# First raw-Bass DLRM tower: one-hot and gathered lookups, per-sample Gram products, DRAM-scratch pair re-layout and a three-layer MLP on hand-placed semaphores

A Trainium2 kernel in raw Bass, reviewed for correctness before it was run.

## The reference

~~~python
import numpy as np
import jax
import jax.numpy as jnp
def _softmax(x, axis=-1):
    return jax.nn.softmax(x, axis=axis)
def _gelu(x):
    return jax.nn.gelu(x, approximate=True)
def _silu(x):
    return jax.nn.silu(x)
def _sigmoid(x):
    return jax.nn.sigmoid(x)
def _layernorm(x, axis=-1, eps=1e-05):
    m = jnp.mean(x, axis=axis, keepdims=True)
    v = jnp.var(x, axis=axis, keepdims=True)
    return (x - m) / jnp.sqrt(v + eps)
def _scatter_add(tgt, idx, src, axis=0):
    return tgt.at[idx].add(src)
def _segment_sum(src, seg, n):
    return jax.ops.segment_sum(src, seg, n)
kernel_name = 'mk_dlrm_tower_d1_rec_r8_0c508f'
def setup_inputs(seed: int=0):
    np.random.seed(seed)
    _w = jnp.asarray
    def _rec_inputs():
        import jax
        import jax.numpy as jnp
        _tk = jax.random.key(seed)
        ids = jnp.stack([jax.random.randint(jax.random.fold_in(_tk, 200 + f), (2048,), 0, v, jnp.int32) for f, v in enumerate([12500, 12500, 1250, 1000, 125000, 1000, 1000, 1000, 1250, 1250, 12500, 12500, 12500, 1250, 12500, 1250, 1250, 1000, 1000, 1250, 1250, 1000, 12500, 1000, 12500, 1250])], axis=1)
        tbl_0 = 0.05 * jax.random.normal(jax.random.fold_in(_tk, 500 + 0), (12500, 128), jnp.float32)
        tbl_1 = 0.05 * jax.random.normal(jax.random.fold_in(_tk, 500 + 1), (12500, 128), jnp.float32)
        tbl_2 = 0.05 * jax.random.normal(jax.random.fold_in(_tk, 500 + 2), (1250, 128), jnp.float32)
        tbl_3 = 0.05 * jax.random.normal(jax.random.fold_in(_tk, 500 + 3), (1000, 128), jnp.float32)
        tbl_4 = 0.05 * jax.random.normal(jax.random.fold_in(_tk, 500 + 4), (125000, 128), jnp.float32)
        tbl_5 = 0.05 * jax.random.normal(jax.random.fold_in(_tk, 500 + 5), (1000, 128), jnp.float32)
        tbl_6 = 0.05 * jax.random.normal(jax.random.fold_in(_tk, 500 + 6), (1000, 128), jnp.float32)
        tbl_7 = 0.05 * jax.random.normal(jax.random.fold_in(_tk, 500 + 7), (1000, 128), jnp.float32)
        tbl_8 = 0.05 * jax.random.normal(jax.random.fold_in(_tk, 500 + 8), (1250, 128), jnp.float32)
        tbl_9 = 0.05 * jax.random.normal(jax.random.fold_in(_tk, 500 + 9), (1250, 128), jnp.float32)
        tbl_10 = 0.05 * jax.random.normal(jax.random.fold_in(_tk, 500 + 10), (12500, 128), jnp.float32)
        tbl_11 = 0.05 * jax.random.normal(jax.random.fold_in(_tk, 500 + 11), (12500, 128), jnp.float32)
        tbl_12 = 0.05 * jax.random.normal(jax.random.fold_in(_tk, 500 + 12), (12500, 128), jnp.float32)
        tbl_13 = 0.05 * jax.random.normal(jax.random.fold_in(_tk, 500 + 13), (1250, 128), jnp.float32)
        tbl_14 = 0.05 * jax.random.normal(jax.random.fold_in(_tk, 500 + 14), (12500, 128), jnp.float32)
        tbl_15 = 0.05 * jax.random.normal(jax.random.fold_in(_tk, 500 + 15), (1250, 128), jnp.float32)
        tbl_16 = 0.05 * jax.random.normal(jax.random.fold_in(_tk, 500 + 16), (1250, 128), jnp.float32)
        tbl_17 = 0.05 * jax.random.normal(jax.random.fold_in(_tk, 500 + 17), (1000, 128), jnp.float32)
        tbl_18 = 0.05 * jax.random.normal(jax.random.fold_in(_tk, 500 + 18), (1000, 128), jnp.float32)
        tbl_19 = 0.05 * jax.random.normal(jax.random.fold_in(_tk, 500 + 19), (1250, 128), jnp.float32)
        tbl_20 = 0.05 * jax.random.normal(jax.random.fold_in(_tk, 500 + 20), (1250, 128), jnp.float32)
        tbl_21 = 0.05 * jax.random.normal(jax.random.fold_in(_tk, 500 + 21), (1000, 128), jnp.float32)
        tbl_22 = 0.05 * jax.random.normal(jax.random.fold_in(_tk, 500 + 22), (12500, 128), jnp.float32)
        tbl_23 = 0.05 * jax.random.normal(jax.random.fold_in(_tk, 500 + 23), (1000, 128), jnp.float32)
        tbl_24 = 0.05 * jax.random.normal(jax.random.fold_in(_tk, 500 + 24), (12500, 128), jnp.float32)
        tbl_25 = 0.05 * jax.random.normal(jax.random.fold_in(_tk, 500 + 25), (1250, 128), jnp.float32)
        _rk = jax.random.fold_in(_tk, 7)
        r_dense_features = -0.000520686 + 1.00062 * jax.random.normal(jax.random.fold_in(_rk, 101), (2048, 128), jnp.float32)
        W_top1 = 0.0405887 * jax.random.normal(jax.random.fold_in(_tk, 801), (607, 512), jnp.float32)
        W_top2 = 0.0441942 * jax.random.normal(jax.random.fold_in(_tk, 802), (512, 256), jnp.float32)
        W_top3 = 0.0625 * jax.random.normal(jax.random.fold_in(_tk, 803), (256, 1), jnp.float32)
        b_top1 = jnp.zeros((512,), jnp.float32)
        b_top2 = jnp.zeros((256,), jnp.float32)
        return (r_dense_features, ids, tbl_0, tbl_1, tbl_2, tbl_3, tbl_4, tbl_5, tbl_6, tbl_7, tbl_8, tbl_9, tbl_10, tbl_11, tbl_12, tbl_13, tbl_14, tbl_15, tbl_16, tbl_17, tbl_18, tbl_19, tbl_20, tbl_21, tbl_22, tbl_23, tbl_24, tbl_25, W_top1, b_top1, W_top2, b_top2, W_top3)
    r_dense_features, ids, tbl_0, tbl_1, tbl_2, tbl_3, tbl_4, tbl_5, tbl_6, tbl_7, tbl_8, tbl_9, tbl_10, tbl_11, tbl_12, tbl_13, tbl_14, tbl_15, tbl_16, tbl_17, tbl_18, tbl_19, tbl_20, tbl_21, tbl_22, tbl_23, tbl_24, tbl_25, W_top1, b_top1, W_top2, b_top2, W_top3 = _rec_inputs()
    def _L0_rec_setup():
        import jax, jax.numpy as jnp
        import numpy as np
        F = 26
        N = F + 1
        _TRIU_I, _TRIU_J = np.triu_indices(N, k=1)
        key = jax.random.key(seed)
        k1, k2 = jax.random.split(key)
        B, D = (2048, 128)
        dense_features = jax.random.normal(k1, (B, D), dtype=jnp.float32)
        sparse_features = jax.random.normal(k2, (B, F, D), dtype=jnp.float32)
        return {'dense_features': dense_features, 'sparse_features': sparse_features}
    _L0_rec_all = _L0_rec_setup()
    _L0_rec_in = {k: v for k, v in _L0_rec_all.items() if k in ()}
    del _L0_rec_all
    return {'r_dense_features': r_dense_features, 'ids': ids, 'tbl_0': tbl_0, 'tbl_1': tbl_1, 'tbl_2': tbl_2, 'tbl_3': tbl_3, 'tbl_4': tbl_4, 'tbl_5': tbl_5, 'tbl_6': tbl_6, 'tbl_7': tbl_7, 'tbl_8': tbl_8, 'tbl_9': tbl_9, 'tbl_10': tbl_10, 'tbl_11': tbl_11, 'tbl_12': tbl_12, 'tbl_13': tbl_13, 'tbl_14': tbl_14, 'tbl_15': tbl_15, 'tbl_16': tbl_16, 'tbl_17': tbl_17, 'tbl_18': tbl_18, 'tbl_19': tbl_19, 'tbl_20': tbl_20, 'tbl_21': tbl_21, 'tbl_22': tbl_22, 'tbl_23': tbl_23, 'tbl_24': tbl_24, 'tbl_25': tbl_25, 'W_top1': W_top1, 'b_top1': b_top1, 'W_top2': W_top2, 'b_top2': b_top2, 'W_top3': W_top3}
def reference(r_dense_features, ids, tbl_0, tbl_1, tbl_2, tbl_3, tbl_4, tbl_5, tbl_6, tbl_7, tbl_8, tbl_9, tbl_10, tbl_11, tbl_12, tbl_13, tbl_14, tbl_15, tbl_16, tbl_17, tbl_18, tbl_19, tbl_20, tbl_21, tbl_22, tbl_23, tbl_24, tbl_25, W_top1, b_top1, W_top2, b_top2, W_top3):
    import jax
    import jax.numpy as jnp
    def _L0_rec_ref(dense_features, sparse_features):
        import jax, jax.numpy as jnp
        import numpy as np
        F = 26
        N = F + 1
        _TRIU_I, _TRIU_J = np.triu_indices(N, k=1)
        combined = jnp.concatenate([dense_features[:, None, :], sparse_features], axis=1)
        interactions = jnp.einsum('bnd,bmd->bnm', combined, combined)
        interactions_flat = interactions[:, _TRIU_I, _TRIU_J]
        return jnp.concatenate([dense_features, interactions_flat], axis=1)
    e = jnp.stack([tbl_0[ids[:, 0]], tbl_1[ids[:, 1]], tbl_2[ids[:, 2]], tbl_3[ids[:, 3]], tbl_4[ids[:, 4]], tbl_5[ids[:, 5]], tbl_6[ids[:, 6]], tbl_7[ids[:, 7]], tbl_8[ids[:, 8]], tbl_9[ids[:, 9]], tbl_10[ids[:, 10]], tbl_11[ids[:, 11]], tbl_12[ids[:, 12]], tbl_13[ids[:, 13]], tbl_14[ids[:, 14]], tbl_15[ids[:, 15]], tbl_16[ids[:, 16]], tbl_17[ids[:, 17]], tbl_18[ids[:, 18]], tbl_19[ids[:, 19]], tbl_20[ids[:, 20]], tbl_21[ids[:, 21]], tbl_22[ids[:, 22]], tbl_23[ids[:, 23]], tbl_24[ids[:, 24]], tbl_25[ids[:, 25]]], axis=1)
    z = _L0_rec_ref(r_dense_features, e)
    z = z.reshape(z.shape[0], -1)
    h = jnp.concatenate([z, r_dense_features], axis=1)
    h = jnp.maximum(h @ W_top1 + b_top1, 0.0)
    h = jnp.maximum(h @ W_top2 + b_top2, 0.0)
    y = h @ W_top3
    return y
_drawn_inputs = setup_inputs
def setup_inputs(seed=0):
    import zlib
    import numpy as np
    out = dict(_drawn_inputs(seed))
    spreads = {'b_top1': (0.0, 0.1), 'b_top2': (0.0, 0.1)}
    factors = {}
    for name, (base, spread) in spreads.items():
        noise = np.random.default_rng([zlib.crc32(name.encode()), seed]).standard_normal(out[name].shape)
        drawn = base * np.exp(spread * noise) if base else spread * noise
        out[name] = jnp.asarray(drawn.astype(out[name].dtype))
    for name, factor in factors.items():
        out[name] = (out[name] * factor).astype(out[name].dtype)
    return out
~~~

## The kernel

A first version; none has passed the check yet.

The kernel computes the whole tower over 8 macros of 256 samples, with all five engines programmed directly and synchronised by counting semaphores. The eight 1000-row tables stay in SBUF as high and low float32r halves and are looked up by one-hot matmuls; the other 18 tables are gathered by indirect DMA and transposed on TensorE. Per-sample 27×27 Gram matrices are computed in four 32-partition column strips. They pass through a DRAM scratch whose row pitch is read back one longer (40 written, 41 read), so that the 351 distinct pairs land on partitions for layer 1. The MLP of one macro is interleaved with the lookups and transposes of the next.

~~~python
from contextlib import ExitStack
import concourse.bass as bass
import numpy as np
from concourse import mybir
BATCH, FIELDS, D = 2048, 26, 128
VOCABS = [12500, 12500, 1250, 1000, 125000, 1000, 1000, 1000, 1250, 1250, 12500, 12500, 12500,
          1250, 12500, 1250, 1250, 1000, 1000, 1250, 1250, 1000, 12500, 1000, 12500, 1250]
H1, H2 = 512, 256
P = 128
ONEHOT_TABLES = [f for f, v in enumerate(VOCABS) if v == 1000]
GATHER_TABLES = [f for f in range(FIELDS) if f not in ONEHOT_TABLES]
NO, NG = len(ONEHOT_TABLES), len(GATHER_TABLES)
VROWS = 125
CHUNKS = 1000 // VROWS
N = FIELDS + 1
NK = N // 2
SLOT_FEATURE = [1 + f for f in ONEHOT_TABLES] + [0] + [1 + f for f in GATHER_TABLES]
DENSE_SLOT = NO
ROWS_IN = 1 + NG
MC = 256
MACROS = BATCH // MC
TILES = 2
STRIPS = 4
SS = P // STRIPS
BANK_SAMPLES = 16
TR_GROUPS = [(g, min(4, ROWS_IN - g)) for g in range(0, ROWS_IN, 4)]
NTR = len(TR_GROUPS)
TR_ACT = len(TR_GROUPS[0::2])
TR_DVE = len(TR_GROUPS[1::2])
ICH = 9
PCH = ICH * NK
NPCH = N // ICH
WRAP = N + NK
M1, M2 = H1 // P, H2 // P
STAGES = 4
def build(nc, dense, ids_gather, ids_onehot, tables, w_dense, w_pairs, b1, w2, b2, w3, out):
    F32, F32R, I32 = mybir.dt.float32, mybir.dt.float32r, mybir.dt.int32
    ALU = mybir.AluOpType
    ACT = mybir.ActivationFunctionType
    ctx = ExitStack()
    with ctx:
        def sb(name, shape, dt=F32):
            return ctx.enter_context(nc.sbuf_tensor(name, shape, dt))
        def bank(name):
            return ctx.enter_context(nc.psum_tensor(name, [P, 512], F32))
        def sem(name):
            return ctx.enter_context(nc.semaphore(name))
        rows = [sb(f"rows{t}", [P, ROWS_IN, D]) for t in range(TILES)]
        idx = [sb(f"idx{t}", [P, NG], I32) for t in range(TILES)]
        ET = sb("ET", [P, MC, N])
        tab_hi = sb("tab_hi", [P, NO, CHUNKS, D], F32R)
        tab_lo = sb("tab_lo", [P, NO, CHUNKS, D], F32R)
        stage = [sb(f"stage{k}", [P, CHUNKS, D]) for k in range(STAGES)]
        onehot = [sb(f"onehot{k}", [P, CHUNKS, MC], F32R) for k in range(2)]
        ids_b = sb("ids_b", [P, NO, MC], I32)
        row_id = sb("row_id", [P, CHUNKS], I32)
        gram = sb("gram", [P, N, TILES * SS])
        pairs = sb("pairs", [P, NPCH, MC])
        denseT = sb("denseT", [P, MC])
        wd = sb("wd", [P, 2, H1])
        wp = sb("wp", [P, NPCH, H1])
        w2s = sb("w2s", [P, M1, H2])
        w3s = sb("w3s", [P, M2])
        b1s = sb("b1s", [P, M1])
        b2s = sb("b2s", [P, M2])
        h1 = sb("h1", [P, M1, MC])
        h2 = sb("h2", [P, M2, MC])
        y = sb("y", [1, MC])
        ident = sb("ident", [P, P])
        TR = [bank("tr_even"), bank("tr_odd")]
        OH = [bank("oh_a"), bank("oh_b")]
        GR = [bank("gr_a"), bank("gr_b")]
        ML = [bank("mlp_a"), bank("mlp_b")]
        scratch = nc.dram_tensor("gram_scratch", [N * (WRAP + 1), MC], F32, kind="Internal").ap()
        scratch_rows = scratch[0:N * WRAP, :].rearrange("(i j) c -> i j c", j=WRAP)
        scratch_pairs = scratch.rearrange("(i k) c -> i k c", k=WRAP + 1)
        ident_zero, ident_made, row_ids_made = sem("ident_zero"), sem("ident_made"), sem("row_ids_made")
        idx_loaded = [sem(f"idx_loaded{t}") for t in range(TILES)]
        dense_loaded = [sem(f"dense_loaded{t}") for t in range(TILES)]
        gathered = [sem(f"gathered{t}") for t in range(TILES)]
        tiles_begun = sem("tiles_begun")
        ids_loaded = sem("ids_loaded")
        table_loaded = [sem(f"table_loaded{k}") for k in range(STAGES)]
        weights_loaded, wd_summed = sem("weights_loaded"), sem("wd_summed")
        hi_made, lo_made = sem("hi_made"), sem("lo_made")
        gram_cleared = sem("gram_cleared")
        onehot_made = sem("onehot_made")
        looked_up = sem("looked_up")
        lookup_copied = sem("lookup_copied")
        transposed = sem("transposed")
        tr_copied_act, tr_copied_dve = sem("tr_copied_act"), sem("tr_copied_dve")
        gram_done, gram_copied = sem("gram_done"), sem("gram_copied")
        scratch_written = sem("scratch_written")
        pairs_loaded = sem("pairs_loaded")
        denseT_made = sem("denseT_made")
        l1_done, h1_made = sem("l1_done"), sem("h1_made")
        l2_done, h2_made = sem("l2_done"), sem("h2_made")
        y_done, y_copied = sem("y_done"), sem("y_copied")
        y_stored = sem("y_stored")
        block = ctx.enter_context(nc.Block())
        @block.sync
        def _(sp):
            def load_tile(tile, t):
                sp.dma_start(idx[t][:, :], ids_gather[tile, :, :]).then_inc(idx_loaded[t], 16)
                sp.dma_start(rows[t][:, 0, :], dense[tile, :, :]).then_inc(dense_loaded[t], 16)
            def load_ids(m):
                sp.dma_start(ids_b[:, :, :], ids_onehot[m, :, :].partition_broadcast(P)).then_inc(ids_loaded, 16)
            def gram_through_scratch(m):
                sp.wait_ge(gram_copied, 4 * m + 4)
                for g in range(STRIPS):
                    cols = slice(g * TILES * SS, (g + 1) * TILES * SS)
                    sp.dma_start(scratch_rows[:, 0:N, cols], gram[32 * g:32 * g + N, :, :]) \
                      .then_inc(scratch_written, 16)
                    sp.dma_start(scratch_rows[N - NK:N, N:WRAP, cols],
                                 gram[32 * g + N - NK:32 * g + N, 0:NK, :]).then_inc(scratch_written, 16)
                sp.wait_ge(scratch_written, 32 * STRIPS * (m + 1))
                for c in range(NPCH):
                    sp.dma_start(pairs[0:PCH, c, :], scratch_pairs[c * ICH:(c + 1) * ICH, 1:1 + NK, :]) \
                      .then_inc(pairs_loaded, 16)
            def store_y(m):
                sp.wait_ge(y_copied, m + 1)
                sp.dma_start(out[bass.ds(m, 1), :], y[0:1, :]) \
                  .then_inc(y_stored, 16)
            def next_tile(m, t):
                sp.wait_ge(transposed, 2 * NTR * m + NTR * (t + 1))
                load_tile((m + 1) * TILES + t, t)
            for t in range(TILES):
                load_tile(t, t)
            load_ids(0)
            for n in range(NO):
                k = n % STAGES
                if n >= STAGES:
                    sp.wait_ge(hi_made, n - STAGES + 1)
                    sp.wait_ge(lo_made, n - STAGES + 1)
                sp.dma_start(stage[k][0:VROWS, :, :], tables[ONEHOT_TABLES[n]].rearrange("(p q) d -> p q d", q=CHUNKS)) \
                  .then_inc(table_loaded[k], 16)
            for dst, src in ((wd, w_dense), (wp[0:PCH], w_pairs), (w2s, w2), (w3s, w3), (b1s, b1), (b2s, b2)):
                sp.dma_start(dst[:], src).then_inc(weights_loaded, 16)
            sp.wait_ge(onehot_made, NO)
            load_ids(1)
            next_tile(0, 0)
            next_tile(0, 1)
            gram_through_scratch(0)
            with sp.Fori(1, MACROS - 1) as m:
                next_tile(m, 0)
                sp.wait_ge(onehot_made, NO * m + NO)
                load_ids(m + 1)
                store_y(m - 1)
                next_tile(m, 1)
                gram_through_scratch(m)
            store_y(MACROS - 2)
            gram_through_scratch(MACROS - 1)
            store_y(MACROS - 1)
            sp.wait_ge(y_stored, 16 * MACROS)
        @block.gpsimd
        def _(pool):
            pool.memset(ident[:, :], 0.0).then_inc(ident_zero, 1)
            pool.iota(row_id[:, :], [[1, CHUNKS]], 0, CHUNKS).then_inc(row_ids_made, 1)
            pool.wait_ge(ident_zero, 1)
            pool.affine_select(out=ident[:, :], in_=ident[:, :], compare_op=ALU.not_equal, fill=1.0,
                               base=0, pattern=[[-1, P]], channel_multiplier=1).then_inc(ident_made, 1)
            def gather_tile(m, t, first):
                pool.wait_ge(idx_loaded[t], 16 * m + 16)
                if not first:
                    pool.wait_ge(transposed, 2 * NTR * (m - 1) + NTR * (t + 1))
                pool.sem_inc(tiles_begun, 1)
                for n, f in enumerate(GATHER_TABLES):
                    pool.indirect_dma_start(
                        out=rows[t][:, 1 + n, :], out_offset=None, in_=tables[f],
                        in_offset=bass.IndirectOffsetOnAxis(ap=idx[t][:, n:n + 1], axis=0),
                    ).then_inc(gathered[t], 16)
            for t in range(TILES):
                gather_tile(0, t, True)
            with pool.Fori(1, MACROS) as m:
                for t in range(TILES):
                    gather_tile(m, t, False)
        @block.tensor
        def _(pe):
            def transpose_group(m, t, g, first):
                f0, nf = TR_GROUPS[g]
                if g == 0:
                    pe.wait_ge(dense_loaded[t], 16 * m + 16)
                    pe.wait_ge(gathered[t], 16 * NG * m + 16 * NG)
                if g % 2 == 0:
                    n = TR_ACT * t + g // 2
                    if not (first and n == 0):
                        pe.wait_ge(tr_copied_act, 2 * TR_ACT * m + n)
                else:
                    n = TR_DVE * t + g // 2
                    if not (first and n == 0):
                        pe.wait_ge(tr_copied_dve, 2 * TR_DVE * m + n)
                for k in range(nf):
                    last = pe.transpose(TR[g % 2][:, k * P:(k + 1) * P], rows[t][:, f0 + k, :], ident[:, :])
                last.then_inc(transposed, 1)
            def lookup(m, n, first):
                pe.wait_ge(onehot_made, NO * m + n + 1)
                if not (first and n < 2):
                    pe.wait_ge(lookup_copied, NO * m + n - 1)
                if first:
                    pe.wait_ge(hi_made, n + 1)
                    pe.wait_ge(lo_made, n + 1)
                for q in range(CHUNKS):
                    for part in (tab_hi, tab_lo):
                        last = pe.matmul(OH[n % 2][:, 0:MC], part[0:VROWS, n, q, :], onehot[n % 2][0:VROWS, q, :],
                                         start=(q == 0 and part is tab_hi), stop=(q == CHUNKS - 1 and part is tab_lo))
                last.then_inc(looked_up, 1)
            def gram_half(m, t, b, half, first):
                if half == 0:
                    if not (first and t == 0):
                        pe.wait_ge(gram_copied, 4 * m + 2 * t + b - 1)
                    if t == 0 and b == 0:
                        pe.wait_ge(lookup_copied, NO * m + NO)
                    if b == 0:
                        pe.wait_ge(tr_copied_act, 2 * TR_ACT * m + TR_ACT * (t + 1))
                        pe.wait_ge(tr_copied_dve, 2 * TR_DVE * m + TR_DVE * (t + 1))
                    if first and t == 0 and b == 0:
                        pe.wait_ge(gram_cleared, 2)
                hs = BANK_SAMPLES // 2
                for s in range(half * hs, (half + 1) * hs):
                    for g in range(STRIPS):
                        c = g * TILES * SS + t * SS + b * BANK_SAMPLES + s
                        last = pe.matmul(GR[b][32 * g:32 * g + N, s * N:(s + 1) * N], ET[:, c, :], ET[:, c, :],
                                         start=True, stop=True)
                if half == 1:
                    last.then_inc(gram_done, 1)
            def layer1(m, c, first):
                if c == 0:
                    pe.wait_ge(pairs_loaded, 16 * NPCH * m + 16 * NPCH)
                    pe.wait_ge(denseT_made, m + 1)
                    if first:
                        pe.wait_ge(weights_loaded, 16 * 6)
                        pe.wait_ge(wd_summed, 1)
                    else:
                        pe.wait_ge(y_copied, m)
                elif c == 1:
                    if not first:
                        pe.wait_ge(h2_made, M2 * m)
                else:
                    pe.wait_ge(h1_made, M1 * m + c - 1)
                hid = slice(c * P, (c + 1) * P)
                pe.matmul(ML[c % 2][:, 0:MC], wd[:, 0, hid], denseT[:, :], start=True, stop=False)
                for k in range(NPCH):
                    last = pe.matmul(ML[c % 2][:, 0:MC], wp[0:PCH, k, hid], pairs[0:PCH, k, :],
                                     start=False, stop=(k == NPCH - 1))
                last.then_inc(l1_done, 1)
            def layer2(m, c):
                pe.wait_ge(h1_made, M1 * m + M1)
                for k in range(M1):
                    last = pe.matmul(ML[c % 2][:, 0:MC], w2s[:, k, c * P:(c + 1) * P], h1[:, k, :],
                                     start=(k == 0), stop=(k == M1 - 1))
                last.then_inc(l2_done, 1)
            def layer3(m):
                pe.wait_ge(h2_made, M2 * m + M2)
                for k in range(M2):
                    last = pe.matmul(ML[0][0:1, 0:MC], w3s[:, k:k + 1], h2[:, k, :],
                                     start=(k == 0), stop=(k == M2 - 1))
                last.then_inc(y_done, 1)
            def tile1_and_grams(m, first):
                gram_half(m, 0, 0, 0, first)
                gram_half(m, 0, 0, 1, first)
                transpose_group(m, 1, 0, first)
                transpose_group(m, 1, 1, first)
                gram_half(m, 0, 1, 0, first)
                transpose_group(m, 1, 2, first)
                transpose_group(m, 1, 3, first)
                gram_half(m, 0, 1, 1, first)
                for g in range(4, NTR):
                    transpose_group(m, 1, g, first)
                for b in range(2):
                    for half in range(2):
                        gram_half(m, 1, b, half, first)
            for n in range(NO):
                lookup(0, n, True)
            pe.wait_ge(ident_made, 1)
            for g in range(NTR):
                transpose_group(0, 0, g, True)
            tile1_and_grams(0, True)
            def macro(m, mlp_first):
                transpose_group(m, 0, 0, False)
                transpose_group(m, 0, 1, False)
                lookup(m, 0, False)
                transpose_group(m, 0, 2, False)
                transpose_group(m, 0, 3, False)
                lookup(m, 1, False)
                for g in range(4, NTR):
                    transpose_group(m, 0, g, False)
                lookup(m, 2, False)
                lookup(m, 3, False)
                layer1(m - 1, 0, mlp_first)
                lookup(m, 4, False)
                layer1(m - 1, 1, mlp_first)
                layer1(m - 1, 2, mlp_first)
                lookup(m, 5, False)
                layer1(m - 1, 3, mlp_first)
                lookup(m, 6, False)
                layer2(m - 1, 0)
                layer2(m - 1, 1)
                lookup(m, 7, False)
                layer3(m - 1)
                tile1_and_grams(m, False)
            macro(1, True)
            with pe.Fori(2, MACROS) as m:
                macro(m, False)
            for c in range(M1):
                layer1(MACROS - 1, c, False)
            for c in range(M2):
                layer2(MACROS - 1, c)
            layer3(MACROS - 1)
        def et_tile(t, f0, nf):
            return ET[:, :, f0:f0 + nf].rearrange("p (g u s) f -> p u f g s", g=STRIPS, u=TILES)[:, t]
        def copy_group(copy, t, g):
            f0, nf = TR_GROUPS[g]
            return copy(et_tile(t, DENSE_SLOT + f0, nf),
                        TR[g % 2][:, 0:nf * P].rearrange("p (f g s) -> p f g s", g=STRIPS, s=SS))
        @block.scalar
        def _(act):
            def copy_lookup(m, n):
                act.wait_ge(looked_up, NO * m + n + 1)
                act.copy(ET[:, :, n], OH[n % 2][:, 0:MC]).then_inc(lookup_copied, 1)
            def copy_transposed(m, t, g, first=False):
                if t == 0 and g == 0 and not first:
                    act.wait_ge(denseT_made, m)
                act.wait_ge(transposed, 2 * NTR * m + NTR * t + g + 1)
                copy_group(act.copy, t, g).then_inc(tr_copied_act, 1)
            def make_h1(m, c):
                act.wait_ge(l1_done, M1 * m + c + 1)
                act.activation(h1[:, c, :], ML[c % 2][:, 0:MC], ACT.Relu, bias=b1s[:, c:c + 1]).then_inc(h1_made, 1)
            def make_h2(m, c):
                act.wait_ge(l2_done, M2 * m + c + 1)
                act.activation(h2[:, c, :], ML[c % 2][:, 0:MC], ACT.Relu, bias=b2s[:, c:c + 1]).then_inc(h2_made, 1)
            def copy_y(m, first):
                act.wait_ge(y_done, m + 1)
                if not first:
                    act.wait_ge(y_stored, 16 * m)
                act.copy(y[0:1, :], ML[0][0:1, 0:MC]).then_inc(y_copied, 1)
            def make_denseT(m):
                act.wait_ge(tr_copied_act, 2 * TR_ACT * m + 2 * TR_ACT)
                act.copy(denseT[:, :], ET[:, :, DENSE_SLOT]).then_inc(denseT_made, 1)
            for n in range(NO):
                act.wait_ge(table_loaded[n % STAGES], 16 * (n // STAGES + 1))
                act.copy(tab_hi[0:VROWS, n, :, :], stage[n % STAGES][0:VROWS, :, :]).then_inc(hi_made, 1)
                if n >= 2:
                    copy_lookup(0, n - 2)
            copy_lookup(0, NO - 2)
            copy_lookup(0, NO - 1)
            for g in range(0, NTR, 2):
                copy_transposed(0, 0, g, True)
            for g in range(0, NTR, 2):
                copy_transposed(0, 1, g)
            make_denseT(0)
            def macro(m, mlp_first):
                copy_transposed(m, 0, 0)
                copy_lookup(m, 0)
                copy_transposed(m, 0, 2)
                copy_lookup(m, 1)
                for g in range(4, NTR, 2):
                    copy_transposed(m, 0, g)
                copy_lookup(m, 2)
                copy_lookup(m, 3)
                make_h1(m - 1, 0)
                copy_lookup(m, 4)
                make_h1(m - 1, 1)
                make_h1(m - 1, 2)
                copy_lookup(m, 5)
                make_h1(m - 1, 3)
                copy_lookup(m, 6)
                make_h2(m - 1, 0)
                make_h2(m - 1, 1)
                copy_lookup(m, 7)
                copy_y(m - 1, mlp_first)
                for g in range(0, NTR, 2):
                    copy_transposed(m, 1, g)
                make_denseT(m)
            macro(1, True)
            with act.Fori(2, MACROS) as m:
                macro(m, False)
            for c in range(M1):
                make_h1(MACROS - 1, c)
            for c in range(M2):
                make_h2(MACROS - 1, c)
            copy_y(MACROS - 1, False)
        @block.vector
        def _(dve):
            def make_onehot(m, n, first):
                if n == 0:
                    dve.wait_ge(ids_loaded, 16 * m + 16)
                if not (first and n < 2):
                    dve.wait_ge(looked_up, NO * m + n - 1)
                dve.tensor_tensor(
                    onehot[n % 2][0:VROWS, :, :],
                    ids_b[0:VROWS, n, :].unsqueeze(1).to_broadcast([VROWS, CHUNKS, MC]),
                    row_id[0:VROWS, :].unsqueeze(2).to_broadcast([VROWS, CHUNKS, MC]),
                    ALU.is_equal).then_inc(onehot_made, 1)
            def copy_transposed(m, t, g):
                dve.wait_ge(transposed, 2 * NTR * m + NTR * t + g + 1)
                copy_group(dve.tensor_copy, t, g).then_inc(tr_copied_dve, 1)
            def copy_gram(m, t, b, first):
                dve.wait_ge(gram_done, 4 * m + 2 * t + b + 1)
                if t == 0 and b == 0 and not first:
                    dve.wait_ge(scratch_written, 32 * STRIPS * m)
                s0 = t * SS + b * BANK_SAMPLES
                dve.tensor_copy(gram[:, :, s0:s0 + BANK_SAMPLES],
                                GR[b][:, 0:BANK_SAMPLES * N].rearrange("p (s j) -> p j s", j=N)) \
                   .then_inc(gram_copied, 1)
            for b in range(2):
                dve.memset(GR[b][:, :], 0.0).then_inc(gram_cleared, 1)
            dve.wait_ge(row_ids_made, 1)
            make_onehot(0, 0, True)
            make_onehot(0, 1, True)
            for n in range(NO):
                dve.wait_ge(hi_made, n + 1)
                dve.tensor_tensor(tab_lo[0:VROWS, n, :, :], stage[n % STAGES][0:VROWS, :, :],
                                  tab_hi[0:VROWS, n, :, :].bitcast(F32), ALU.subtract).then_inc(lo_made, 1)
                if n + 2 < NO:
                    if n >= 0:
                        make_onehot(0, n + 2, True)
            for g in range(1, NTR, 2):
                copy_transposed(0, 0, g)
            dve.wait_ge(weights_loaded, 16 * 6)
            dve.tensor_tensor(wd[:, 0, :], wd[:, 0, :], wd[:, 1, :], ALU.add).then_inc(wd_summed, 1)
            def tile1_and_grams(m, first, last):
                copy_gram(m, 0, 0, first)
                copy_transposed(m, 1, 1)
                copy_transposed(m, 1, 3)
                if not last:
                    make_onehot(m + 1, 0, False)
                copy_gram(m, 0, 1, first)
                if not last:
                    make_onehot(m + 1, 1, False)
                copy_gram(m, 1, 0, first)
                copy_gram(m, 1, 1, first)
            def macro(m, last):
                copy_transposed(m, 0, 1)
                make_onehot(m, 2, False)
                copy_transposed(m, 0, 3)
                for n in range(3, NO):
                    make_onehot(m, n, False)
                tile1_and_grams(m, False, last)
            tile1_and_grams(0, True, False)
            with dve.Fori(1, MACROS - 1) as m:
                macro(m, False)
            macro(MACROS - 1, True)
def _pair_rows():
    found = []
    for i in range(N):
        for k in range(1, NK + 1):
            a, b = sorted((SLOT_FEATURE[i], SLOT_FEATURE[(i + k) % N]))
            found.append(D + a * N - a * (a + 1) // 2 + b - a - 1)
    return np.array(found)
def kernel(**inputs):
    import concourse.bacc as bacc
    from concourse.bass_utils import run_bass_kernel_spmd
    def tiled(a):
        a = a.reshape(MACROS, STRIPS, TILES, SS, a.shape[1]).transpose(0, 2, 1, 3, 4)
        return a.reshape(MACROS * TILES, P, a.shape[-1])
    ids = np.asarray(inputs["ids"])
    w_top1 = np.asarray(inputs["W_top1"])
    ends = w_top1.shape[0] - D
    arrays = {
        "dense": tiled(np.asarray(inputs["r_dense_features"])),
        "ids_gather": tiled(ids[:, GATHER_TABLES]),
        "ids_onehot": ids[:, ONEHOT_TABLES].reshape(MACROS, MC, NO).transpose(0, 2, 1),
        "w_dense": np.stack([w_top1[0:D], w_top1[ends:ends + D]], axis=1),
        "w_pairs": w_top1[_pair_rows()].reshape(NPCH, PCH, H1).transpose(1, 0, 2),
        "b1": np.asarray(inputs["b_top1"]).reshape(M1, P).T,
        "w2": np.asarray(inputs["W_top2"]).reshape(M1, P, H2).transpose(1, 0, 2),
        "b2": np.asarray(inputs["b_top2"]).reshape(M2, P).T,
        "w3": np.asarray(inputs["W_top3"]).reshape(M2, P).T,
    }
    for f in range(FIELDS):
        arrays[f"tbl_{f}"] = np.asarray(inputs[f"tbl_{f}"])
    arrays = {name: np.ascontiguousarray(a) for name, a in arrays.items()}
    nc = bacc.Bacc("TRN2", target_bir_lowering=False, num_devices=1)
    aps = {name: nc.dram_tensor(name, a.shape, mybir.dt.from_np(a.dtype), kind="ExternalInput").ap()
           for name, a in arrays.items()}
    out = nc.dram_tensor("out", (MACROS, MC), mybir.dt.float32, kind="ExternalOutput").ap()
    build(nc, aps["dense"], aps["ids_gather"], aps["ids_onehot"], [aps[f"tbl_{f}"] for f in range(FIELDS)],
          aps["w_dense"], aps["w_pairs"], aps["b1"], aps["w2"], aps["b2"], aps["w3"], out)
    r = run_bass_kernel_spmd(nc, [arrays], core_ids=[0])
    return r.results[0]["out"].reshape(BATCH, 1)
~~~

## The check

The check is the build for the chip, then a run in the instruction-level simulator with its race detector on. The run must end, and the outputs must be finite and agree with the reference within bounds. The ways it can end:

A. it passes
B. a data race: two accesses to the same memory (SBUF, PSUM or DRAM) that nothing orders, a PSUM bank conflict among them
C. a semaphore race: a wait that different increments can meet, or an increment or clear that is not ordered with a wait and can change what the wait sees
D. deadlock or hang: instructions wait on each other for ever, whether the build finds the cycle, the simulator stops, or the run times out
E. NaN or inf turns up in an output or on the way
F. wrong values: finite, but they differ from the reference by more than the check allows
G. a read of memory that was never written or still holds another tile's data, or an access out of bounds
H. the build refuses the kernel: no space, an operand or instruction that the hardware rules do not allow, or a check of the builder such as low-precision accumulation
I. the chip stops the program with an error

## The review, before the run

Constants: NO=8, NG=18, N=27, NK=13, NTR=5 (3 ACT groups, 2 DVE groups), MACROS=8.

**Space.** SBUF comes to about 186,800 bytes per partition, under the roughly 208 KiB usable. PSUM uses exactly eight banks.

**PSUM banks.**
- TR: an even group waits `tr_copied_act` ≥ 6m+n and an odd group `tr_copied_dve` ≥ 4m+n, so every earlier copy from that bank is done.
- OH: `lookup_copied` ≥ 8m+n-1 covers lookup n-2, the last user of the bank.
- GR: `gram_copied, 4 * m + 2 * t + b - 1` covers the use two back.
- ML: c=2 and c=3 wait for h1 0 and 1, layer 2 for all four h1, layer 3 for both h2. The next layer 1 waits `y_copied` for bank 0 and `h2_made` for bank 1.
- GR partitions 27–31 of each strip are read by `copy_gram` but never written by a matmul. The memset behind `gram_cleared` initialises them, and `start=True` clears bits, not data.

**SBUF reuse.**
- ET: lookups and transposes of macro m+1 follow the Grams of m in PE order, and matmuls complete in order. Tile 1 copies overlap tile 0 Grams on disjoint columns. ACT and DVE write disjoint slots.
- Slot 8: `act.wait_ge(denseT_made, m)` protects the same-engine read before overwrite.
- denseT is rewritten only after `l1_done` for all four chunks.
- rows and idx reload after `transposed` reaches 10m+5(t+1), which itself follows the full `gathered` count.
- stage reload waits on both `hi_made` and `lo_made`. ids_b reload waits `onehot_made` ≥ 8m+8.
- gram: `scratch_written` ≥ 128m. Each macro issues 4×2 DMAs × 16 = 128.
- y: `y_stored` ≥ 16m.

**DRAM scratch.** The next writes follow the previous reads through `pairs_loaded` → layer 1 → later Grams → `gram_done` → `gram_copied` → SP. Row i·41+k equals i·40+(i+k), which is column (i+k) mod 27. The largest row read is 26·41+13 = 1079, below the 1080 rows addressed for writing. Wrapped columns are read only for i ≥ 14, which the second DMA writes. No unwritten row is read.

**Semaphores.** Every semaphore shared by several DMAs (`gathered`, `weights_loaded`, `scratch_written`, `pairs_loaded`) is waited on only at its full total. The next round of increments follows that wait. `tiles_begun` has no waiter and is harmless.

**Deadlock.**
- In the prologue, lookup n needs lo n. DVE makes lo n before one-hot n+2, and ACT copies lookup n-2 after hi n, so there is no cycle.
- In steady state, DVE's one-hot (m+1,0) sits before `copy_gram(m,0,1)`. It needs `load_ids(m+1)`, which SP issues after `onehot_made` 8m+8 and before `store_y` or `next_tile(m,1)`, so SP is free to issue it.
- The tails match: SP loops 1..6, DVE 1..6 plus 7, PE and ACT 1 plus 2..7.

**Layout.**
- Sample c = 64g+32t+s agrees across `tiled`, ET, the scratch columns and the output.
- Table row 8p+q matches the iota.
- `_pair_rows` matches triu indexing, and 27·13 = 351 = 3·117.
- Both dense blocks of W_top1 (rows 0 and 479) are summed into wd.

**Numerics.** Lookups use hi plus lo in float32r; everything else is fp32. The tab_lo subtraction and PSUM accumulation keep nearly all mantissa bits.

**Least trusted.**
- `sp.dma_start(pairs[0:PCH, c, :], scratch_pairs[...])` pairs a [117, 256] destination with a [9, 13, 256] source. The element counts agree, but a shape check could refuse it. If lowering split the SBUF partitions as 9×13, the Trainium skill's DMA page says a later dimension that steps partitions mis-addresses.
- Second is the fp32 column-strip matmul at output partition 96. The Trainium skill's TensorE page lists 0/32/64/96 as legal column positions.
- Third, the interleaved ET writes by ACT and DVE need a race detector that compares exact bytes.

Chances: A 0.63, B 0.09, C 0.03, D 0.03, E 0.01, F 0.05, G 0.03, H 0.12, I 0.01.

Forecast: A.

## The result

The version passed the check.

## Why

The build accepted the kernel, and the simulated run ended without a race report and with values inside the bounds. No earlier try and no run with a part left out is shown, so the reasons below are read from the code. What each slip would do is not run.

**Scratch and `pairs`, reused every macro.** SP never waits on `pairs_loaded`. The order comes through other engines. `layer1(m - 1, 0, mlp_first)` waits for all three loads of macro m-1, and PE issues it before the Grams of macro m. `copy_gram` waits on `gram_done`, and SP waits on `gram_copied, 4 * m + 4`. The same chain puts all four layer 1 chunks ahead of the next write into `pairs`. SP's own order holds it a second time: `store_y(m - 1)` stands before `gram_through_scratch(m)` and waits on `y_copied`, which follows layer 3 and so layer 1 of macro m-1.

**The 40/41 pitch.** Row i·41+k is i·40+(i+k). Row 26 with k=1 is 1067 = 26·40+27, the first wrapped column. The second DMA, into `scratch_rows[N - NK:N, N:WRAP, cols]`, fills wrapped columns 27 to 39 for i = 14 to 26. Without it, reads with i+k ≥ 27 would meet unwritten DRAM. The wait `32 * STRIPS * (m + 1)` counts both DMAs of all four strips: 8 × 16 = 128 per macro. Half that total could be met while some had not landed.

**Gram banks.** Matmuls write partitions 32g to 32g+26, yet `copy_gram` reads all 128. The memset of `GR[b]`, with PE behind `gram_cleared, 2`, gives the other five partitions of each strip a value. Without it the copy would read memory never written. Each Gram is a single `start=True, stop=True` matmul, so clearing bits for a later sample cannot spoil a finished one.

**ET.** Lookups and transposes of the next macro follow the Grams of this one on PE, and the copies wait on `looked_up` or `transposed`. While tile 0 Grams read, tile 1 copies write other samples. The pass shows that the race detector accepted this split. `act.wait_ge(denseT_made, m)` keeps slot 8 until `make_denseT` has read it.

**MLP banks.** Bank 0 carries chunks 0 and 2, layer 2 chunk 0 and layer 3. The waits are `h1_made` 4m+1, `h1_made` 4m+4, `h2_made` 2m+2, then `y_copied` for the next macro. Each is the evacuation of the previous use or later. ACT reads `b1s` without waiting on `weights_loaded`, but `l1_done` follows PE's wait for all 96.

**One-hot cycle.** DVE's `make_onehot(m + 1, 0, False)` needs ids that SP loads after `onehot_made` 8m+8, all of which DVE made earlier. Had `load_ids(m + 1)` stood after `gram_through_scratch(m)`, DVE would wait for the ids before the copies SP was waiting for. That would be a deadlock.

**Values.** Sample c = 64g+32t+s agrees in `tiled`, `et_tile` and the scratch columns. `tab_lo` holds what rounding to `tab_hi` drops, itself stored as float32r.

The evidence does not give the error margin, nor how the [117, 256] destination of the `pairs` load was lowered. It shows only that the build took it and the simulated values agreed.

## On a chip

No chip run is shown. By the Trainium skill's page "DMA: Bandwidth & Descriptors", a DMA whose SBUF side steps partitions in a later dimension builds and runs but mis-addresses, so how the `pairs` load pairs 117 partitions with a 9×13 source needs checking on a chip. From the code alone, the float32r rounding behind `tab_hi` and `tab_lo` is also shown only as the simulator models it.

## The review in hindsight

The forecast was right. What decided it was following reuse through other engines instead of looking for a direct wait. "`pairs_loaded` → layer 1 → later Grams → `gram_done` → `gram_copied` → SP" closed the place where SP shows no wait on `pairs_loaded`, and the 41-row arithmetic closed the unwritten-read suspicion with the bound 1079 < 1080 and the wrapped columns that the second DMA writes for i ≥ 14. The deadlock paragraph checked the position of `load_ids(m + 1)` in SP's order, which is what keeps DVE moving.

The first doubt, the [117, 256] against [9, 13, 256] shapes, could not be settled from the lines shown. Leaving it as a share of H was reasonable, and the build accepted it.

There is a small gap in coverage. The buffer list does not mention reuse of `pairs`, `h1` and `h2`, nor that ACT reads the biases with no wait of its own on `weights_loaded`. `h1`, `h2` and the biases are safe through PE order and the `l1_done` and `l2_done` waits, and `pairs` through the same chain as the scratch, but the review did not say so.

## What to carry to other kernels

In hand-synchronised kernels, when the engine that overwrites a buffer has no wait on its readers, trace the chain through the other engines and check that each link stands before the next in program order, and that on that engine program order also orders the completions. For a wait on a semaphore that several DMAs in flight together raise, count those DMAs and require their full total, since a partial count does not say which data landed. Where a copy reads more PSUM partitions than the matmuls write, look for the memset that fills the rest and for the wait that orders it.
